# A change to a kernel

A Trainium2 kernel in raw Bass. Each change is traced through the code before it is run; then its result is given, and at the end why.

## The inputs

From the reference program:

~~~python
kernel_name = 'mk_vit_tower_postln_d1_tok_img1024_r4_6b3ebd'
~~~

The reference program's inputs, by name, type and shape:

~~~text
x: float32 [16, 3, 96, 96]
L0_tok_W_lin: float32 [256, 768]
L0_tok_b_lin: float32 [256]
L0_tok_class_token: float32 [1, 1, 256]
L0_tok_position_embeddings: float32 [1, 37, 256]
L0_attn_Wq: float32 [256, 1024]
L0_attn_Wk: float32 [256, 1024]
L0_attn_Wv: float32 [256, 512]
L0_attn_Wa: float32 [256, 8]
L0_attn_Wb: float32 [256, 8]
L0_attn_Wg: float32 [256, 512]
L0_attn_Wo: float32 [512, 256]
L0_attn_A_log: float32 [8]
L0_attn_dt_bias: float32 [8]
L0_attn_conv_q: float32 [1024, 4]
L0_attn_conv_k: float32 [1024, 4]
L0_attn_conv_v: float32 [512, 4]
L0_attn_o_norm_w: float32 [64]
L0_ffn_weight_q: int8 [256, 256]
L0_ffn_weight_scale: float32 [256]
L0_ffn_bias: float32 [256]
~~~

## The kernel

This version passes the check below. Parts that the changes do not touch are left out, as marked.

~~~python
from contextlib import ExitStack
import numpy as np
import concourse.bass as bass
from concourse import mybir
F32 = mybir.dt.float32
BF16 = mybir.dt.bfloat16
I8 = mybir.dt.int8
I32 = mybir.dt.int32
ALU = mybir.AluOpType
ACT = mybir.ActivationFunctionType
AX = mybir.AxisListType
P = 128
NSEQ, T, TP = 16, 37, 40
SEAT = 64
NCP = NSEQ // 2
ROWS = SEAT + TP
NTOK = NSEQ * T
HSEQ = NSEQ // 2
HTOK = HSEQ * T
D = 256
DC = D // P
NF = 6
NPATCH = T - 1
HPATCH = HSEQ * NPATCH
H, KD, VD = 8, 128, 64
NPAIR = H // 2
KS = 4
BL = 10
NB = TP // BL
CW = NCP * TP
EPS_NORM2 = 1e-12
EPS_RMS = 1e-5
EPS_LN = 1e-5
EPS_Q = 1e-6
MAGIC = 12582912.0
LOWM, LOWU = BL // 2, BL // 2 - 1
LOWN = (LOWM - 1) * LOWU
HIGHN = (BL - LOWM) * (BL - 1)
NR = LOWN + HIGHN
TRI = 2 * BL
QCOL = 488
PARA = 32
XPW = KS - 1 + NSEQ * TP
NC = 5
WARM = 8
NT = 5
TAIL = NTOK - (NT - 1) * P
GROUPS = ((0, 1, 2), (3, 4))
LN_STEPS = tuple(2 * len(g) + 1 for g in GROUPS)
Q_STEPS = tuple(len(g) + 2 for g in GROUPS)
C_ID = 0
C_IDB = C_ID + P
C_ME = C_IDB + CW
C_MD = C_ME + TP
C_LOC = C_MD + TP
C_END = C_LOC + BL
ZEROED = NC + 2 + 4 + 1 + 6
def rows_of(n):
    return P if n < NT - 1 else TAIL
def group_of(n):
    return 0 if n < len(GROUPS[0]) else 1
def vit_layer(nc, xT, wlin, wq, wk, wv, wg, wab, wo, pos, vecs, taps, adt, onw, consts, sels, wffn, fvec, out):
    with ExitStack() as ctx:
        def sb(name, shape, dt=F32):
            return ctx.enter_context(nc.sbuf_tensor(name, shape, dt))
        def bank2(name):
            return ctx.enter_context(nc.psum_tensor(name, [P, 2, 512], F32))
        def sem(name):
            return ctx.enter_context(nc.semaphore(name))
# ... lines 70 to 73 left out
        vec_sb = sb("vec_sb", [P, 2, DC])
        tap_sb = sb("tap_sb", [P, NPAIR * NC * KS])
        wab_sb = sb("wab_sb", [P, DC, 2 * H])
        adt_sb = sb("adt_sb", [PARA + H, 2])
        onw_sb = sb("onw_sb", [P, 1])
        wk_sb = sb("wk_sb", [P, NPAIR, DC, 2 * KD])
        wq_sb = sb("wq_sb", [P, NPAIR, DC, 2 * KD])
        wv_sb = sb("wv_sb", [P, NPAIR, DC, 2 * VD])
        wg_sb = sb("wg_sb", [P, NPAIR, DC, 2 * VD])
        wo_sb = sb("wo_sb", [P, NPAIR, D])
        wf8 = sb("wf8", [P, DC * D // 4], I32)
        wf = sb("wf", [P, DC, D], BF16)
        fv_sb = sb("fv_sb", [P, 2, D])
        idb16 = sb("idb16", [P, P], BF16)
        hT = sb("hT", [P, DC, NTOK])
        clsp = sb("clsp", [P, DC])
        posb = sb("posb", [P, DC, NPATCH])
        ebeta = sb("ebeta", [ROWS, NCP * H])
        ebeta1 = sb("ebeta1", [ROWS, NCP * H])
        rbeta = sb("rbeta", [ROWS, NCP * H])
        beta = sb("beta", [ROWS, NCP, H])
        expA = sb("expA", [PARA + H, 1])
        negA = sb("negA", [PARA + H, 1])
        zabs, zexp, zln, zpos, zsp = [sb(n, [PARA + H, HTOK]) for n in ("zabs", "zexp", "zln", "zpos", "zsp")]
        alpha = sb("alpha", [PARA + H, CW])
        rest = [sb(f"rest{j}", [PARA + H, CW]) for j in range(2)]
        mid = sb("mid", [PARA + H, CW], BF16)
        parts = sb("parts", [ROWS, 2, CW], BF16)
        sel32 = sb("sel32", [ROWS, H * ROWS])
        sel = sb("sel", [ROWS, H * ROWS], BF16)
        xp = [sb(f"xp{c}", [P, XPW]) for c in range(NC)]
        conv = [sb(f"conv{c}", [P, NTOK]) for c in range(NC)]
        KQ = [sb(f"KQ{h}", [P, NSEQ, 2, TP]) for h in range(2)]
        qsq = [sb(f"qsq{h}", [P, NSEQ, TP]) for h in range(2)]
        vT = sb("vT", [P, NSEQ * SEAT])
        gateT = sb("gateT", [P, NPAIR, NTOK])
        dec = [sb(f"dec{h}", [ROWS, CW]) for h in range(2)]
        E = [[sb(f"E{p}{h}", [ROWS, NCP, 2, TP]) for h in range(2)] for p in range(2)]
        Xd = sb("Xd", [ROWS, 2, NCP, TP])
        xg = sb("xg", [ROWS, 2 * NCP, BL])
        xgd = sb("xgd", [ROWS, 2 * NCP, BL])
        xgc = sb("xgc", [ROWS, 2 * NCP, BL])
        n2r = sb("n2r", [ROWS, 2 * NCP])
        n2 = sb("n2", [ROWS, 2 * NCP])
        rk2 = sb("rk2", [ROWS, 2 * NCP])
        cs = sb("cs", [ROWS, 2 * NCP])
        kn = [sb(f"kn{p}", [ROWS, 2 * NCP]) for p in range(2)]
        eq = sb("eq", [ROWS, 2, 2, NCP])
        half_c = sb("half_c", [ROWS, 2 * NCP])
        mhalf_c = sb("mhalf_c", [P, NCP])
        spr = [sb(f"spr{h}", [ROWS, NCP, NR]) for h in range(2)]
        tri = sb("tri", [ROWS, 2, NCP, BL])
        tric = sb("tric", [ROWS, 2, NCP, BL])
        tmp = sb("tmp", [ROWS, 2, NCP, BL])
        T0 = [sb(f"T0{h}", [ROWS, NCP, TP]) for h in range(2)]
        ZP = [sb(f"ZP{h}", [ROWS, NCP, 2 * TP]) for h in range(2)]
        R = sb("R", [ROWS, NCP, 2, VD])
        y = [sb(f"y{h}", [ROWS, NCP, VD]) for h in range(2)]
        osb = [sb(f"osb{h}", [ROWS, NCP, VD]) for h in range(2)]
        osq = [sb(f"osq{h}", [ROWS, NCP, VD]) for h in range(2)]
        osum = [sb(f"osum{h}", [ROWS, NCP]) for h in range(2)]
# ... lines 135 to 137 left out
        OT = sb("OT", [P, NPAIR, NTOK])
        def tiles_in(flat, j=0):
            return flat[:, j * NT * D:(j + 1) * NT * D].rearrange("p (n d) -> p n d", d=D)
# ... lines 141 to 165 left out
        PA, PS, PR, PY = bank2("PA"), bank2("PS"), bank2("PR"), bank2("PY")
        PSN = PS[:, :, :].rearrange("p b n -> p (b n)").rearrange("p (n c) -> p n c", c=P)
        PYN = PY[:, :, :].rearrange("p b n -> p (b n)").rearrange("p (n c) -> p n c", c=P)
        SC = (PSN, PYN)
        PAN = PA[:, :, :].rearrange("p b n -> p (b n)").rearrange("p (n c) -> p n c", c=P)
        PX = [(PR[:, 0, :], PR[:, 1, :], PS[:, 0, :])[n // 2][0:rows_of(n), (n % 2) * D:(n % 2 + 1) * D] for n in range(NT)]
        PF = [(PY[:, 0, :], PY[:, 1, :], PS[:, 1, :])[n // 2][0:rows_of(n), (n % 2) * D:(n % 2 + 1) * D] for n in range(NT)]
        PQT = [PA[:, group_of(n), :].bitcast(BF16)[:, (n % 3) * DC * P:(n % 3 + 1) * DC * P]
               .rearrange("p (c t) -> p c t", c=DC)[:, :, 0:rows_of(n)] for n in range(NT)]
        small_loaded = sem("small_loaded")
        cst_loaded = sem("cst_loaded")
        sel_loaded = sem("sel_loaded")
        wk_loaded = [sem(f"wk_loaded{p}") for p in range(NPAIR)]
        wq_loaded = [sem(f"wq_loaded{p}") for p in range(NPAIR)]
        wv_loaded = [sem(f"wv_loaded{p}") for p in range(NPAIR)]
        wg_loaded = [sem(f"wg_loaded{p}") for p in range(NPAIR)]
        tail_loaded = sem("tail_loaded")
        patch_loaded = [sem(f"patch_loaded{j}") for j in range(NF)]
        late_patch_loaded = [sem(f"late_patch_loaded{j}") for j in range(NF)]
        zeroed = sem("zeroed")
        warm_zeroed = sem("warm_zeroed")
        patch_done = sem("patch_done")
        h_step = sem("h_step")
        beta_done = sem("beta_done")
        alphaz_done = sem("alphaz_done")
        beta_act = sem("beta_act")
        alpha_act = sem("alpha_act")
        alpha_dve = sem("alpha_dve")
        beta_dve = sem("beta_dve")
        parts_step = sem("parts_step")
        proj_done = [sem(f"proj_done{c}") for c in range(NC)]
        xp_copied = [sem(f"xp_copied{c}") for c in range(NC)]
        gate_done = sem("gate_done")
        gate_silu = sem("gate_silu")
        conv0_made = [sem(f"conv0_made{c}") for c in range(NC)]
        conv_tap = [sem(f"conv_tap{c}") for c in range(NC)]
        silu_done = [sem(f"silu_done{c}") for c in range(NC)]
        sq_done = sem("sq_done")
        qnorm_done = sem("qnorm_done")
        eq_made = sem("eq_made")
        vtrans_done = sem("vtrans_done")
        r_made = sem("r_made")
        spread_a_done = sem("spread_a_done")
        decay_scanned = sem("decay_scanned")
        scores_done = sem("scores_done")
        e_made = sem("e_made")
        xd_made = sem("xd_made")
        em_made = sem("em_made")
        blk_step = sem("blk_step")
        kn_made = sem("kn_made")
        xgc_made = sem("xgc_made")
        spread_made = sem("spread_made")
        rep_done = sem("rep_done")
        tri_step = sem("tri_step")
        t0_made = sem("t0_made")
        zp_done = sem("zp_done")
        zp_copied = sem("zp_copied")
        solve_done = sem("solve_done")
        y_made = sem("y_made")
        osb_made = sem("osb_made")
        osq_made = sem("osq_made")
        o_step = sem("o_step")
        onrm_made = sem("onrm_made")
        ogn_made = sem("ogn_made")
        otrans_done = sem("otrans_done")
        ot_made = sem("ot_made")
# ... lines 232 to 255 left out
        def _(sp):
# ... lines 257 to 278 left out
            sp.wait_ge(late_res_made, 2)
            sp.dma_start(out[4 * P:NTOK, :], res[0:TAIL, 4, :]).then_inc(stored, 16)
            sp.wait_ge(stored, 16 * 3)
        @block.gpsimd
        def _(gp):
            for c in range(NC):
                gp.memset(xp[c][:, :], 0.0).then_inc(zeroed, 1)
            gp.memset(alpha[:, :], 0.0).then_inc(zeroed, 1)
            gp.memset(parts[:, :, :], 0.0).then_inc(zeroed, 1)
            for h in range(2):
                gp.memset(KQ[h][:, :, :, T:], 0.0).then_inc(zeroed, 1)
                gp.memset(qsq[h][:, :, T:], 0.0).then_inc(zeroed, 1)
            gp.memset(vT[:, :].rearrange("p (n s) -> p n s", s=SEAT)[:, :, T:], 0.0).then_inc(zeroed, 1)
            gp.memset(half_c[:, :], 0.5).then_inc(zeroed, 1)
            gp.memset(mhalf_c[:, :], -0.5).then_inc(zeroed, 1)
            gp.memset(ones[:, :], 1.0).then_inc(zeroed, 1)
            gp.memset(mv1[:, :, :], 0.0).then_inc(zeroed, 1)
            gp.memset(mv2[:, :, :], 0.0).then_inc(zeroed, 1)
            gp.memset(amax[:, :], 1.0).then_inc(zeroed, 1)
            gp.wait_ge(cst_loaded, 16)
            gp.wait_ge(zeroed, ZEROED)
            def own_block(h, v):
                gp.wait_ge(e_made, 2 * v + h + 1)
                if v > 0:
                    gp.wait_ge(blk_step, 6 * (v - 1) + 1)
                gp.tensor_tensor(Xd[:, h, :, :], E[v % 2][h][:, :, 0, :], mask_d.unsqueeze(1).broadcast_to([ROWS, NCP, TP]),
                                 ALU.mult).then_inc(xd_made, 1)
            def off_diagonal(h, v):
                gp.wait_ge(xd_made, 2 * v + h + 1)
                gp.tensor_tensor(E[v % 2][h][:, :, 0, :], E[v % 2][h][:, :, 0, :], mask_e.unsqueeze(1).broadcast_to([ROWS, NCP, TP]),
                                 ALU.mult).then_inc(em_made, 1)
            def k_norm(v):
                gp.wait_ge(blk_step, 6 * v + 4)
                if v > 1:
                    gp.wait_ge(r_made, 2 * (v - 1))
                gp.tensor_tensor(kn[v % 2][:, :], n2[:, :], half_c[:, :], ALU.pow).then_inc(kn_made, 1)
            def o_scale(h, u):
                gp.wait_ge(o_step, 4 * u + 2 * h + 2)
                gp.tensor_tensor(onrm[h][:, :], omean[h][:, :], mhalf_c[0:ROWS, :], ALU.pow).then_inc(onrm_made, 1)
            def o_normed(h, u):
                gp.wait_ge(onrm_made, 2 * u + h + 1)
                gp.wait_ge(osb_made, 2 * u + h + 1)
                if u > 0:
                    gp.wait_ge(otrans_done, 2 * u)
                gp.tensor_tensor(ogn[:, :, h, :], osb[h][:, :, :], onrm[h][:, :].unsqueeze(2).broadcast_to([ROWS, NCP, VD]),
                                 ALU.mult).then_inc(ogn_made, 1)
            for u in range(-1, NPAIR):
                v = u + 1
                if v < NPAIR:
                    own_block(0, v)
                    own_block(1, v)
                if u > 0:
                    for h in range(2):
                        o_scale(h, u - 1)
                        o_normed(h, u - 1)
                if v < NPAIR:
                    k_norm(v)
                    off_diagonal(0, v)
                    off_diagonal(1, v)
            for h in range(2):
                o_scale(h, NPAIR - 1)
                o_normed(h, NPAIR - 1)
            gp.wait_ge(tail_loaded, 16 * 4)
            def deviation(g, norm):
                step, rs, made = ((ln1_step, rs1, rs1_made), (ln2_step, rs2, rs2_made))[norm]
                t = slice(GROUPS[g][0], GROUPS[g][-1] + 1)
                gp.wait_ge(step[g], LN_STEPS[g])
                gp.tensor_tensor(rs[:, t], ve[:, norm, t], mhalf_c[:, 0:len(GROUPS[g])], ALU.pow).then_inc(made, 1)
            def with_bias(n):
                gp.wait_ge(h1_made, n + 1)
                r = rows_of(n)
                gp.tensor_tensor(h1b[0:r, n, :], h1[0:r, n, :], fv_sb[0:r, 1, :], ALU.add).then_inc(h1b_made, 1)
            def residual(n):
                gp.wait_ge(scaled_made, n + 1)
                gp.wait_ge(h1b_made, n + 1)
                gp.tensor_tensor(x2[:, n, :], f2[:, n, :], h1b[:, n, :], ALU.add).then_inc(x2_made[0], 1)
            deviation(0, 0)
            deviation(1, 0)
            for n in range(NT):
                with_bias(n)
            for n in GROUPS[0]:
                residual(n)
            deviation(0, 1)
            deviation(1, 1)
        @block.scalar
        def _(act):
            act.dma_start(pos_sb[:, :, :], pos).then_inc(small_loaded, 16)
            act.dma_start(vec_sb[:, :, :], vecs).then_inc(small_loaded, 16)
            act.dma_start(wab_sb[:, :, :], wab).then_inc(small_loaded, 16)
            act.dma_start(adt_sb[:, :], adt).then_inc(small_loaded, 16)
            act.dma_start(tap_sb[:, :], taps).then_inc(small_loaded, 16)
            def copy_xp(c, w):
                if w > 0:
                    act.wait_ge(conv_tap[c], 3 * w)
                dst = xp[c][:, KS - 1:XPW].rearrange("p (n t) -> p n t", t=TP)
                for half in range(2):
                    act.wait_ge(proj_done[c], 2 * w + half + 1)
                    act.activation(dst[:, half * HSEQ:(half + 1) * HSEQ, 0:T],
                                   PA[:, half, 0:HTOK].rearrange("p (n t) -> p n t", t=T),
                                   ACT.Copy).then_inc(xp_copied[c], 1)
            def tap0(c, w):
                act.wait_ge(xp_copied[c], 2 * w + 2)
                if w > 0:
                    act.wait_ge(silu_done[c], w)
                j = (w * NC + c) * KS
                act.activation(conv[c][:, :].rearrange("p (n t) -> p n t", t=T),
                               xp[c][:, 0:NSEQ * TP].rearrange("p (n t) -> p n t", t=TP)[:, :, 0:T], ACT.Copy,
                               scale=tap_sb[:, j:j + 1]).then_inc(conv0_made[c], 1)
            def silu(c, w):
                act.wait_ge(conv_tap[c], 3 * w + 3)
                src = conv[c][:, :].rearrange("p (n t) -> p n t", t=T)
                if c < 4:
                    if w > 0:
                        act.wait_ge(scores_done, 2 * (w - 1) + c // 2 + 1)
                    dst = KQ[c // 2][:, :, c % 2, 0:T]
                else:
                    if w > 0:
                        act.wait_ge(vtrans_done, 2 * w)
                    dst = vT[:, :].rearrange("p (n s) -> p n s", s=SEAT)[:, :, 0:T]
                act.activation(dst, src, ACT.Silu).then_inc(silu_done[c], 1)
            def square_q(h, v):
                act.wait_ge(silu_done[2 * h + 1], v + 1)
                if v > 0:
                    act.wait_ge(qnorm_done, 2 * (v - 1) + h + 1)
                act.activation(qsq[h][:, :, 0:T], KQ[h][:, :, 1, 0:T], ACT.Square).then_inc(sq_done, 1)
            def gate(p):
                for half in range(2):
                    act.wait_ge(gate_done, 2 * p + half + 1)
                    act.activation(gateT[:, p, half * HTOK:(half + 1) * HTOK], PA[:, half, 0:HTOK],
                                   ACT.Silu).then_inc(gate_silu, 1)
            def copy_zp(h, half, u):
                act.wait_ge(zp_done, 4 * u + 2 * h + half + 1)
                n = slice(half * NCP // 2, (half + 1) * NCP // 2)
                act.activation(ZP[h][:, n, :], SC[h][0:ROWS, n, 0:2 * TP], ACT.Copy).then_inc(zp_copied, 1)
            def copy_o(h, u):
                act.wait_ge(solve_done, 8 * u + 6 + h + 1)
                if u > 0:
                    act.wait_ge(ogn_made, 2 * (u - 1) + h + 1)
                act.activation(osq[h][:, :, :].rearrange("p n v -> p (n v)"), PY[0:ROWS, h, :], ACT.Square).then_inc(osq_made, 1)
                act.activation(osb[h][:, :, :].rearrange("p n v -> p (n v)"), PY[0:ROWS, h, :], ACT.Copy).then_inc(osb_made, 1)
            def softplus():
                act.wait_ge(alphaz_done, 1)
                act.activation(zabs[:, :], PY[0:PARA + H, 0, 0:HTOK], ACT.Abs, bias=adt_sb[:, 1:2]).then_inc(alpha_act, 1)
                act.wait_ge(alpha_act, 2)
                act.activation(zexp[:, :], zabs[:, :], ACT.Exp, scale=-1.0).then_inc(alpha_act, 1)
                act.wait_ge(alpha_act, 3)
                act.activation(zln[:, :], zexp[:, :], ACT.Ln, bias=1.0).then_inc(alpha_act, 1)
            def exp_alpha():
                act.wait_ge(alpha_dve, 3)
                act.activation(alpha[:, :].rearrange("p (n t) -> p n t", t=TP)[:, :, 1:T],
                               zsp[:, :].rearrange("p (n t) -> p n t", t=T)[:, :, 1:T],
                               ACT.Exp, scale=negA[:, 0:1]).then_inc(alpha_act, 1)
            def exp_beta():
                act.wait_ge(beta_done, 1)
                act.activation(ebeta[:, :], PR[0:ROWS, 0, 0:NCP * H], ACT.Exp, scale=-1.0).then_inc(beta_act, 1)
            act.wait_ge(small_loaded, 16 * 5)
            act.activation(expA[:, :], adt_sb[:, 0:1], ACT.Exp).then_inc(alpha_act, 1)
            act.wait_ge(zeroed, ZEROED)
            copy_xp(0, 0)
            tap0(0, 0)
            softplus()
            copy_xp(1, 0)
            exp_alpha()
            tap0(1, 0)
            exp_beta()
            copy_xp(2, 0)
            tap0(2, 0)
            silu(0, 0)
            copy_xp(3, 0)
            tap0(3, 0)
            silu(1, 0)
            square_q(0, 0)
            silu(2, 0)
            for u in range(-1, NPAIR):
                v, w = u + 1, u + 2
                if u < 0:
                    copy_xp(0, w)
                    tap0(0, w)
                    silu(3, v)
                    square_q(1, v)
                    copy_xp(1, w)
                    tap0(1, w)
                else:
                    if w < NPAIR:
                        copy_xp(0, w)
                        tap0(0, w)
                    silu(4, u)
                    if w < NPAIR:
                        copy_xp(1, w)
                    for h in range(2):
                        copy_zp(h, 0, u)
                        copy_zp(h, 1, u)
                    if w < NPAIR:
                        tap0(1, w)
                if w < NPAIR:
                    silu(0, w)
                    copy_xp(2, w)
                    tap0(2, w)
                    silu(1, w)
                    square_q(0, w)
                    copy_xp(3, w)
                    tap0(3, w)
                    silu(2, w)
                if u >= 0:
                    gate(u)
                if v < NPAIR:
                    copy_xp(4, v)
                    tap0(4, v)
                if u >= 0:
                    copy_o(0, u)
                    copy_o(1, u)
                if w < NPAIR:
                    silu(3, w)
                    square_q(1, w)
            def norm1(n):
                act.wait_ge(nm1_made, group_of(n) + 1)
                r = rows_of(n)
                act.activation(h1[0:r, n, :], PX[n], ACT.Identity, bias=nm1[0:r, n:n + 1],
                               scale=rs1[0:r, n:n + 1]).then_inc(h1_made, 1)
            def rounded(n):
                g, r = group_of(n), rows_of(n)
                act.wait_ge(q_step[g], Q_STEPS[g])
                act.activation(hr[0:r, n, :], h1[0:r, n, :], ACT.Copy, bias=MAGIC, scale=rqs[0:r, n:n + 1]).then_inc(hr_made, 1)
            def integers(n):
                r = rows_of(n)
                act.wait_ge(hr_made, n + 1)
                act.activation(hq[0:r, n, :], hr[0:r, n, :], ACT.Copy, bias=-MAGIC).then_inc(hq_made, 1)
            def norm2(n):
                act.wait_ge(nmr_made, 1)
                act.activation(res[:, n, :], x2[:, n, :], ACT.Identity, bias=nmr[:, n:n + 1],
                               scale=rs2[:, n:n + 1]).then_inc(res_made, 1)
            for n in range(NT):
                norm1(n)
            rounded(0)
            rounded(1)
            integers(0)
            rounded(2)
# ... lines 516 to 524 left out
        def _(dve):
            dve.memset(warm[:, :], 0.0).then_inc(warm_zeroed, 1)
            dve.wait_ge(small_loaded, 16 * 5)
            for m in range(DC):
                dve.tensor_scalar(posb[:, m, :], pos_sb[:, m, 1:T], vec_sb[:, 0, m:m + 1], None, ALU.add).then_inc(h_step, 1)
            dve.tensor_tensor(clsp[:, :], vec_sb[:, 1, :], pos_sb[:, :, 0], ALU.add).then_inc(h_step, 1)
            dve.wait_ge(zeroed, ZEROED)
            dve.wait_ge(h_step, 3)
            hv = hT[:, :, :].rearrange("p c (n t) -> p c n t", t=T)
            for m in range(DC):
                dve.tensor_copy(hv[:, m, :, 0], clsp[:, m:m + 1].broadcast_to([P, NSEQ])).then_inc(h_step, 1)
            for half in range(2):
                for m in range(DC):
                    dve.wait_ge(patch_done, half * DC + m + 1)
                    src = (PA, PS)[m][:, half, 0:HPATCH].rearrange("p (n t) -> p n t", t=NPATCH)
                    dve.tensor_tensor(hv[:, m, half * HSEQ:(half + 1) * HSEQ, 1:T], src,
                                      posb[:, m:m + 1, :].broadcast_to([P, HSEQ, NPATCH]),
                                      ALU.add).then_inc(h_step, 1)
            def tap(c, j, w):
                if j == 1:
                    dve.wait_ge(conv0_made[c], w + 1)
                else:
                    dve.wait_ge(conv_tap[c], 3 * w + j - 1)
                i = (w * NC + c) * KS + j
                y_c = conv[c][:, :].rearrange("p (n t) -> p n t", t=T)
                dve.scalar_tensor_tensor(y_c, xp[c][:, j:j + NSEQ * TP].rearrange("p (n t) -> p n t", t=TP)[:, :, 0:T],
                                         tap_sb[:, i:i + 1], y_c, ALU.mult, ALU.add).then_inc(conv_tap[c], 1)
            def taps(c, w):
                for j in range(1, KS):
                    tap(c, j, w)
            def softplus_max():
                dve.wait_ge(alpha_act, 2)
                dve.tensor_scalar(zpos[:, :], PY[0:PARA + H, 0, 0:HTOK], adt_sb[:, 1:2], 0.0, ALU.add, ALU.max).then_inc(alpha_dve, 1)
            def softplus_sum():
                dve.wait_ge(alpha_act, 4)
                dve.wait_ge(alpha_dve, 2)
                dve.tensor_tensor(zsp[:, :], zln[:, :], zpos[:, :], ALU.add).then_inc(alpha_dve, 1)
            def make_beta():
                dve.wait_ge(beta_act, 1)
                dve.tensor_scalar(ebeta1[:, :], ebeta[:, :], 1.0, None, ALU.add).then_inc(beta_dve, 1)
                dve.wait_ge(beta_dve, 1)
                dve.reciprocal(rbeta[:, :], ebeta1[:, :]).then_inc(beta_dve, 1)
                dve.wait_ge(beta_dve, 2)
                dve.tensor_scalar(beta[:, :, :].rearrange("p n h -> p (n h)"), rbeta[:, :], 2.0, None, ALU.mult).then_inc(beta_dve, 1)
# ... lines 569 to 583 left out
            def scan(h, v):
                dve.wait_ge(spread_a_done, 2 * v + h + 1)
                if v > 0:
                    dve.wait_ge(e_made, 2 * (v - 1) + h + 1)
                dve.tensor_tensor_scan(dec[h][:, :], PR[0:ROWS, h, 0:CW], idb, 0.0,
                                       ALU.mult, ALU.add).then_inc(decay_scanned, 1)
            def decayed(h, v):
                dve.wait_ge(decay_scanned, 2 * v + h + 1)
                dve.wait_ge(scores_done, 2 * v + h + 1)
                if v > 1:
                    dve.wait_ge(zp_done, 4 * (v - 2) + 2 * h + 2)
                dve.tensor_tensor(E[v % 2][h][:, :, :, :], SC[h][0:ROWS, :, 0:2 * TP].rearrange("p n (x t) -> p n x t", t=TP),
                                  dec[h][:, :].rearrange("p (n t) -> p n t", t=TP).unsqueeze(2).broadcast_to([ROWS, NCP, 2, TP]),
                                  ALU.mult).then_inc(e_made, 1)
            def block_scales(v):
                b = 6 * v
                dve.wait_ge(xd_made, 2 * v + 2)
                dve.tensor_reduce(xg[:, :, :], Xd[:, :, :, :].rearrange("p h n (b m) -> p (h n) m b", m=BL),
                                  AX.X, ALU.add).then_inc(blk_step, 1)
                dve.wait_ge(blk_step, b + 1)
                dve.tensor_tensor(xgd[:, :, :], xg[:, :, :], place.unsqueeze(1).broadcast_to([ROWS, 2 * NCP, BL]),
                                  ALU.mult).then_inc(blk_step, 1)
                dve.wait_ge(blk_step, b + 2)
                dve.tensor_reduce(n2r[:, :], xgd[:, :, :], AX.X, ALU.add).then_inc(blk_step, 1)
                dve.wait_ge(blk_step, b + 3)
                if v > 0:
# ... lines 610 to 616 left out
            def scaled_block(v):
                dve.wait_ge(blk_step, 6 * v + 6)
                if v > 0:
                    dve.wait_ge(rep_done, 2 * v)
                dve.tensor_tensor(xgc[:, :, :], xg[:, :, :], cs[:, :].unsqueeze(2).broadcast_to([ROWS, 2 * NCP, BL]),
                                  ALU.mult).then_inc(xgc_made, 1)
# ... lines 623 to 633 left out
            def q_norm(v):
                dve.wait_ge(rep_done, 2 * v + 2)
                if v > 1:
                    dve.wait_ge(o_step, 4 * (v - 2) + 4)
                dve.tensor_scalar(eq[:, v % 2, :, :], PR[0:ROWS, :, QCOL:QCOL + NCP],
                                  EPS_NORM2, EPS_RMS, ALU.max, ALU.mult).then_inc(eq_made, 1)
            def sub_start(v):
                if v > 0:
                    dve.wait_ge(t0_made, 2 * v)
                dve.tensor_copy(tri[:, :, :, :].rearrange("p h n u -> p (h n) u"),
                                place.unsqueeze(1).broadcast_to([ROWS, 2 * NCP, BL])).then_inc(tri_step, 1)
            def sub_product(m, v):
                at = (m - 1) * LOWU if m < LOWM else LOWN + (m - LOWM) * (BL - 1)
                entries = PR[0:ROWS, :, 0:NCP * NR].rearrange("p h (n r) -> p h n r", r=NR)[:, :, :, at:at + m]
                dve.wait_ge(rep_done, 2 * v + 2)
                dve.wait_ge(tri_step, v * TRI + 2 * (BL - m) - 1)
                dve.tensor_tensor(tmp[:, :, :, 0:m], entries, tri[:, :, :, m:m + 1].broadcast_to([ROWS, 2, NCP, m]),
                                  ALU.mult).then_inc(tri_step, 1)
            def sub_difference(m, v):
                dve.wait_ge(tri_step, v * TRI + 2 * (BL - m))
                dve.tensor_tensor(tri[:, :, :, 0:m], tri[:, :, :, 0:m], tmp[:, :, :, 0:m], ALU.subtract).then_inc(tri_step, 1)
            def sub_end(v):
                dve.wait_ge(tri_step, v * TRI + TRI - 1)
                dve.tensor_tensor(tric[:, :, :, :].rearrange("p h n u -> p (h n) u"),
                                  tri[:, :, :, :].rearrange("p h n u -> p (h n) u"),
                                  cs[:, :].unsqueeze(2).broadcast_to([ROWS, 2 * NCP, BL]), ALU.mult).then_inc(tri_step, 1)
            def expand(h, v):
                dve.wait_ge(tri_step, v * TRI + TRI)
                if v > 0:
                    dve.wait_ge(zp_done, 4 * (v - 1) + 2 * h + 2)
                dve.tensor_tensor(T0[h][:, :, :].rearrange("p n (b u) -> p n b u", u=BL),
                                  tric[:, h, :, :].unsqueeze(2).broadcast_to([ROWS, NCP, NB, BL]),
                                  mask_d.rearrange("p (b u) -> p b u", u=BL).unsqueeze(1).broadcast_to([ROWS, NCP, NB, BL]),
                                  ALU.mult).then_inc(t0_made, 1)
            def rhs(half, v):
                dve.wait_ge(kn_made, v + 1)
                if v > 0:
                    dve.wait_ge(y_made, 6 * v)
                dve.wait_ge(vtrans_done, 2 * v + half + 1)
                n = slice(half * NCP // 2, (half + 1) * NCP // 2)
                dve.tensor_tensor(R[:, n, :, :], PAN[0:ROWS, n, :].rearrange("p n (h v) -> p n h v", h=2),
                                  kn[v % 2][:, :].rearrange("p (h n) -> p n h", h=2)[:, n, :].unsqueeze(3).broadcast_to([ROWS, NCP // 2, 2, VD]),
                                  ALU.mult).then_inc(r_made, 1)
            def y_round(h, j, u):
                dve.wait_ge(solve_done, 8 * u + 2 * j + h + 1)
                dve.tensor_tensor(y[h][:, :, :], R[:, :, h, :],
                                  PY[0:ROWS, h, :].rearrange("p (n v) -> p n v", v=VD),
                                  ALU.subtract).then_inc(y_made, 1)
            def o_norm(h, u):
                dve.wait_ge(osq_made, 2 * u + h + 1)
                if u > 0:
                    dve.wait_ge(onrm_made, 2 * (u - 1) + h + 1)
                dve.tensor_reduce(osum[h][:, :], osq[h][:, :, :], AX.X, ALU.add).then_inc(o_step, 1)
                dve.wait_ge(o_step, 4 * u + 2 * h + 1)
                dve.wait_ge(eq_made, u + 1)
                dve.scalar_tensor_tensor(omean[h][:, :], osum[h][:, :], 1.0 / VD, eq[:, u % 2, h, :],
                                         ALU.mult, ALU.add).then_inc(o_step, 1)
            def gated(u):
                dve.wait_ge(otrans_done, 2 * u + 2)
                dve.wait_ge(gate_silu, 2 * u + 2)
                dve.tensor_tensor(OT[:, u, :].rearrange("p (n t) -> p n t", t=T),
                                  PA[:, :, :].rearrange("p b n -> p (b n)").rearrange("p (n s) -> p n s", s=SEAT)[:, :, 0:T],
                                  gateT[:, u, :].rearrange("p (n t) -> p n t", t=T), ALU.mult).then_inc(ot_made, 1)
            dve.wait_ge(alpha_act, 1)
            dve.tensor_scalar(negA[:, :], expA[:, :], -1.0, None, ALU.mult).then_inc(alpha_dve, 1)
            taps(0, 0)
            softplus_max()
            softplus_sum()
            taps(1, 0)
            make_beta()
            dve.wait_ge(cst_loaded, 16)
            taps(2, 0)
            taps(3, 0)
            def out_weights():
                dve.wait_ge(tail_loaded, 16 * 4)
                dve.tensor_scalar(wo_sb[:, :, :], wo_sb[:, :, :], onw_sb[:, 0:1], None, ALU.mult).then_inc(wo_ready, 1)
            def ffn_weights():
                dve.tensor_copy(wf[:, :, :].rearrange("p c n -> p (c n)"), wf8[:, :].bitcast(I8)).then_inc(ffn_weights_made, 1)
                dve.tensor_copy(idb16[:, :], ident).then_inc(ffn_weights_made, 1)
            for u in range(-1, NPAIR):
                v, w = u + 1, u + 2
                front, back, ahead = v < NPAIR, u >= 0, w < NPAIR
                if front:
                    scan(0, v)
                    scan(1, v)
                if back:
                    tap(4, 1, u)
                if front:
                    decayed(0, v)
                if back:
                    tap(4, 2, u)
                    tap(4, 3, u)
                if front:
                    decayed(1, v)
                if u > 0:
                    o_norm(0, u - 1)
                    o_norm(1, u - 1)
                if ahead:
                    tap(0, 1, w)
                    tap(0, 2, w)
                if front:
                    block_scales(v)
                    scaled_block(v)
                    spread(0, v)
                    spread(1, v)
                    sub_start(v)
                if back:
                    rhs(0, u)
                    rhs(1, u)
                if ahead:
                    tap(0, 3, w)
                    tap(1, 1, w)
                if u == -1:
                    split_alpha()
                if u == NPAIR - 1:
                    out_weights()
                    ffn_weights()
                if front:
                    q_norm(v)
                for m in range(BL - 1, 0, -1):
                    if front:
                        sub_product(m, v)
                    if ahead and m == 9: tap(1, 2, w)
                    if ahead and m == 7: tap(1, 3, w)
                    if ahead and m in (5, 4, 3): tap(2, 6 - m, w)
                    if front:
                        sub_difference(m, v)
                    if back and m in (8, 7, 6, 5, 4, 3):
                        y_round(m % 2, (8 - m) // 2, u)
                    if u > 0 and m == 7:
# ... lines 764 to 773 left out
            def bank_full(n):
                return min(n // 2 * 2 + 2, NT)
            def moments(g, norm, step):
                st, mv = ((st1, mv1), (st2, mv2))[norm]
                k = len(GROUPS[g])
                t = slice(GROUPS[g][0], GROUPS[g][-1] + 1)
                for i, n in enumerate(GROUPS[g]):
                    r = rows_of(n)
                    dve.wait_ge(step[g], i + 1)
                    dve.bn_aggr(mv[0:r, n, :], st[0:r, n, :]).then_inc(step[g], 1)
                dve.wait_ge(step[g], 2 * k)
                dve.tensor_scalar(ve[:, norm, t], mv[:, t, 1], EPS_LN, None, ALU.add).then_inc(step[g], 1)
            def stats(g):
                for n in GROUPS[g]:
                    r = rows_of(n)
                    dve.wait_ge(x1_done, bank_full(n))
                    dve.bn_stats(st1[0:r, n, :], PX[n]).then_inc(ln1_step[g], 1)
                moments(g, 0, ln1_step)
            def centre(g, mv, rs, nm, made, done):
                t = slice(GROUPS[g][0], GROUPS[g][-1] + 1)
                dve.wait_ge(made, g + 1)
                dve.scalar_tensor_tensor(nm[:, t], mv[:, t, 0], -1.0, rs[:, t], ALU.mult, ALU.mult).then_inc(done, 1)
# ... lines 796 to 805 left out
            def clip(g):
                for n in GROUPS[g]:
                    dve.wait_ge(qT_done, GROUPS[g][-1] + 1)
                    dve.tensor_scalar(hqT[:, n, :, 0:rows_of(n)], PQT[n], -128.0, 127.0, ALU.max, ALU.min).then_inc(hqT_made, 1)
            def scaled(g):
                for n in GROUPS[g]:
                    r = rows_of(n)
                    dve.wait_ge(ffn_done, min(bank_full(n), GROUPS[g][-1] + 1))
                    dve.scalar_tensor_tensor(f2[0:r, n, :], PF[n], qs[0:r, n:n + 1], fv_sb[0:r, 0, :],
                                             ALU.mult, ALU.mult).then_inc(scaled_made, 1)
            def residuals():
                for n in GROUPS[1]:
                    r = rows_of(n)
                    dve.wait_ge(scaled_made, n + 1)
                    dve.wait_ge(h1b_made, n + 1)
                    dve.tensor_tensor(x2[0:r, n, :], f2[0:r, n, :], h1b[0:r, n, :], ALU.add).then_inc(x2_made[1], 1)
            def stats2(g):
                for i, n in enumerate(GROUPS[g]):
                    r = rows_of(n)
                    dve.wait_ge(x2_made[g], i + 1)
                    dve.bn_stats(st2[0:r, n, :], x2[0:r, n, :]).then_inc(ln2_step[g], 1)
                moments(g, 1, ln2_step)
            def late_norm2():
                dve.wait_ge(rs2_made, 2)
                for n in GROUPS[1]:
                    r = rows_of(n)
                    dve.tensor_scalar(res[0:r, n, :], x2[0:r, n, :], mv2[0:r, n, 0:1], rs2[0:r, n:n + 1],
                                      ALU.subtract, ALU.mult).then_inc(late_res_made, 1)
# ... lines 834 to 849 left out
        def _(pe):
# ... lines 851 to 853 left out
            for half in range(2):
                for j in range(NF):
                    if half == 0:
                        pe.wait_ge(patch_loaded[j], 32)
                    else:
                        pe.wait_ge(late_patch_loaded[j], 16)
                    for m in range(DC):
# ... lines 861 to 865 left out
            def take(half, sem, value):
                if read[half] is not None:
                    pe.wait_ge(*read[half])
                read[half] = (sem, value)
            w_of = ((wk_sb, wk_loaded, 0), (wq_sb, wq_loaded, 0), (wk_sb, wk_loaded, 1), (wq_sb, wq_loaded, 1), (wv_sb, wv_loaded, 0))
            def project(c, w, halves=(0, 1)):
                wt, landed, h = w_of[c]
                pe.wait_ge(landed[w], 16)
                for half in halves:
                    take(half, xp_copied[c], 2 * w + half + 1)
                    for k in range(DC):
                        mm = pe.matmul(PA[:, half, 0:HTOK], wt[:, w, k, h * KD:(h + 1) * KD],
                                       hT[:, k, half * HTOK:(half + 1) * HTOK], start=(k == 0), stop=(k == DC - 1))
                    mm.then_inc(proj_done[c], 1)
            def gates(p, halves=(0, 1)):
                pe.wait_ge(wg_loaded[p], 16)
                for half in halves:
                    take(half, gate_silu, 2 * p + half + 1)
                    for k in range(DC):
                        mm = pe.matmul(PA[:, half, 0:HTOK], wg_sb[:, p, k, :],
                                       hT[:, k, half * HTOK:(half + 1) * HTOK], start=(k == 0), stop=(k == DC - 1))
                    mm.then_inc(gate_done, 1)
            def alpha_of():
                for par in range(2):
                    for c in range(DC):
                        mm = pe.matmul(PY[par * PARA:par * PARA + H, 0, 0:HTOK], wab_sb[:, c, 0:H],
                                       hT[:, c, :].rearrange("p (n x t) -> p n x t", x=2, t=T)[:, :, par, :],
                                       start=(c == 0), stop=(c == DC - 1))
                mm.then_inc(alphaz_done, 1)
            def beta_of():
                for n in range(NCP):
                    for s in range(2):
                        for c in range(DC):
                            at = (2 * n + s) * T
                            mm = pe.matmul(PR[s * SEAT:s * SEAT + T, 0, n * H:(n + 1) * H], hT[:, c, at:at + T], wab_sb[:, c, H:2 * H],
                                           start=(c == 0), stop=(c == DC - 1))
                mm.then_inc(beta_done, 1)
            def spread_alpha(h, v):
# ... lines 904 to 909 left out
                if v == 0:
                    n = PARA + H
                    mm = pe.matmul(PR[0:ROWS, h, 0:CW], sel32[0:n, at:at + ROWS], alpha[:, :], start=True, stop=True)
                else:
                    for j in range(2):
                        mm = pe.matmul(PR[0:ROWS, h, 0:CW], sel[:, at:at + ROWS], parts[:, j, :], start=(j == 0), stop=(j == 1))
                mm.then_inc(spread_a_done, 1)
            def scores(h, v):
# ... lines 918 to 921 left out
                if h == 1 and v > 1:
                    pe.wait_ge(osb_made, 2 * (v - 1))
                for n in range(NCP):
                    for s in range(2):
# ... lines 926 to 928 left out
            def q_norm(h, v):
                pe.wait_ge(sq_done, 2 * v + h + 1)
                pe.wait_ge(decay_scanned, 2 * v + h + 1)
                for n in range(NCP):
                    for s in range(2):
                        mm = pe.matmul(PR[s * SEAT:s * SEAT + TP, h, QCOL + n:QCOL + n + 1], qsq[h][:, 2 * n + s, :], ones[:, :],
                                       start=True, stop=True)
                mm.then_inc(qnorm_done, 1)
            def replicate(h, v):
                pe.wait_ge(spread_made, 4 * v + 2 * h + 2)
                pe.wait_ge(decay_scanned, 2 * v + h + 1)
                for s in range(2):
                    r = slice(s * SEAT, s * SEAT + TP)
                    mm = pe.matmul(PR[r, h, 0:NCP * NR], cst[r, C_MD:C_MD + TP],
                                   spr[h][r, :, :].rearrange("p n r -> p (n r)"), start=True, stop=True)
                mm.then_inc(rep_done, 1)
            def v_trans(v):
                pe.wait_ge(silu_done[4], v + 1)
                for half in range(2):
                    take(half, r_made, 2 * v + half + 1)
                    for n in range(half * NCP // 2, (half + 1) * NCP // 2):
                        mm = pe.transpose(PAN[0:ROWS, n, :], vT[:, n * P:n * P + ROWS], ident)
                    mm.then_inc(vtrans_done, 1)
            def zp(h, u):
                pe.wait_ge(t0_made, 2 * u + h + 1)
                pe.wait_ge(em_made, 2 * u + h + 1)
                if u + 1 < NPAIR:
                    pe.wait_ge(e_made, 2 * (u + 1) + h + 1)
                for half in range(2):
                    for n in range(half * NCP // 2, (half + 1) * NCP // 2):
                        for s in range(2):
                            r = slice(s * SEAT, s * SEAT + TP)
                            mm = pe.matmul(SC[h][r, n, 0:2 * TP], T0[h][r, n, :],
                                           E[u % 2][h][r, n, :, :].rearrange("p x t -> p (x t)"), start=True, stop=True)
                    mm.then_inc(zp_done, 1)
            def solve(h, j, u):
                if j == 0:
                    pe.wait_ge(zp_copied, 4 * u + 4)
                    pe.wait_ge(r_made, 2 * u + 2)
                    if u > 0:
                        pe.wait_ge(osb_made, 2 * (u - 1) + h + 1)
                else:
                    pe.wait_ge(y_made, 6 * u + 2 * (j - 1) + h + 1)
                at = TP if j == NB - 1 else 0
                for n in range(NCP):
                    for s in range(2):
                        r = slice(s * SEAT, s * SEAT + TP)
                        mm = pe.matmul(PY[r, h, n * VD:(n + 1) * VD], ZP[h][r, n, at:at + TP],
                                       y[h][r, n, :] if j else R[r, n, h, :], start=True, stop=True)
                mm.then_inc(solve_done, 1)
            def o_trans(u):
                pe.wait_ge(ogn_made, 2 * u + 2)
                for half in range(2):
                    take(half, ot_made, u + 1)
                    for n in range(half * NCP // 2, (half + 1) * NCP // 2):
                        mm = pe.transpose(PAN[:, n, 0:ROWS], ogn[:, n, :, :].rearrange("p h v -> p (h v)"), cst[0:ROWS, C_ID:C_ID + ROWS])
                    mm.then_inc(otrans_done, 1)
            def attn_out(n, pairs):
                t = slice(n * P, n * P + rows_of(n))
                last = n % 2 == 1 or n == NT - 1
                if 0 in pairs:
                    for c in range(DC):
                        pe.matmul(PX[n][:, c * P:(c + 1) * P], hT[:, c, t], ident, start=(c == 0 and n % 2 == 0), stop=False)
                for k in pairs:
                    mm = pe.matmul(PX[n], OT[:, k, t], wo_sb[:, k, :], start=False, stop=(k == NPAIR - 1 and last))
                return mm
            pe.wait_ge(small_loaded, 16 * 5)
            read[:] = [(h_step, 7), (h_step, 9)]
            project(0, 0)
            alpha_of()
            project(1, 0)
            beta_of()
            project(2, 0)
            project(3, 0)
            pe.wait_ge(cst_loaded, 16)
            pe.wait_ge(sel_loaded, 16)
            pe.wait_ge(alpha_act, 5)
            for u in range(-1, NPAIR):
                v, w = u + 1, u + 2
                front, back, ahead = v < NPAIR, u >= 0, w < NPAIR
                if u == 0:
                    pe.wait_ge(parts_step, 7)
                if front:
                    spread_alpha(0, v)
                    spread_alpha(1, v)
                    scores(0, v)
                if ahead:
                    project(0, w)
                if front:
                    scores(1, v)
                if ahead:
                    project(1, w)
                if back:
                    zp(0, u)
                    v_trans(u)
                    zp(1, u)
                if front:
                    q_norm(0, v)
                    q_norm(1, v)
                if ahead:
                    project(2, w)
                if front:
                    replicate(0, v)
                    replicate(1, v)
                if u == NPAIR - 1:
                    pe.wait_ge(wo_ready, 1)
                for j in range(NB):
                    for h in range(2):
                        if back:
                            solve(h, j, u)
                    if u > 0 and j == 0:
                        o_trans(u - 1)
                    if ahead and j in (1, 2):
                        project(3, w, (j - 1,))
                    if back and j in (2, 3):
                        gates(u, (j - 2,))
                    if u == NPAIR - 1 and j < NB - 1:
                        attn_out(j, range(u - 1))
                if front:
                    project(4, v)
                if u == NPAIR - 1:
                    attn_out(3, range(u - 1))
                    attn_out(4, range(u - 1))
                    pe.wait_ge(ot_made, u)
                    for n in range(NT):
                        attn_out(n, (u - 1,))
            o_trans(NPAIR - 1)
            pe.wait_ge(ot_made, NPAIR)
            for n in range(NT):
                attn_out(n, (NPAIR - 1,)).then_inc(x1_done, 1)
            def q_trans(n):
                r = rows_of(n)
                pe.wait_ge(hq_made, n + 1)
                for c in range(DC):
                    mm = pe.transpose(PQT[n][:, c, :], hq[0:r, n, c * P:(c + 1) * P], idb16[0:r, 0:r])
                mm.then_inc(qT_done, 1)
            def ffn(n):
                pe.wait_ge(hqT_made, n + 1)
                if n == 3:
                    pe.wait_ge(scaled_made, 3)
                for c in range(DC):
                    mm = pe.matmul(PF[n], hqT[:, n, c, 0:rows_of(n)], wf[:, c, :], start=(c == 0), stop=(c == DC - 1))
                mm.then_inc(ffn_done, 1)
# ... lines 1072 to 1077 left out
def constants():
# ... lines 1079 to 1085 left out
    c[:, C_IDB:C_IDB + CW] = np.tile((loc[:, None] == t[None]) & valid, (1, NCP))
# ... lines 1087 to 1090 left out
def selectors():
    c = np.zeros((ROWS, H, ROWS), np.float32)
    side = np.arange(ROWS) // SEAT
    for part in range(2):
        for par in range(2):
            for h in range(H):
                c[part * SEAT + par * PARA + h, h, :] = side == par
    return c.reshape(ROWS, H * ROWS)
def by_pair(w, width):
    return w.reshape(DC, P, NPAIR, width).transpose(2, 1, 0, 3)
def kernel(**inputs):
# ... lines 1102 to 1104 left out
    g = lambda n: a["L0_" + n]
    x = a["x"].reshape(NSEQ, 3, 6, 16, 6, 16).transpose(1, 3, 5, 0, 2, 4).reshape(NF, P, 2, HPATCH).transpose(2, 0, 1, 3)
    wlin = g("tok_W_lin").T.reshape(NF, P, D)
    pos = g("tok_position_embeddings")[0].T.reshape(DC, P, T).transpose(1, 0, 2)
    vecs = np.stack([g("tok_b_lin").reshape(DC, P).T, g("tok_class_token").reshape(DC, P).T], 1)
    ck = g("attn_conv_k").reshape(NPAIR, 2, KD, KS)
    cq = g("attn_conv_q").reshape(NPAIR, 2, KD, KS)
    cv = g("attn_conv_v").reshape(NPAIR, 2 * VD, KS)
    taps = np.stack([ck[:, 0], cq[:, 0], ck[:, 1], cq[:, 1], cv], 1)
    wab = np.concatenate([g("attn_Wa"), g("attn_Wb")], 1).reshape(DC, P, 2 * H).transpose(1, 0, 2)
# ... lines 1115 to 1131 left out
    args = [nc.dram_tensor(k, v.shape, mybir.dt.from_np(v.dtype), kind="ExternalInput").ap() for k, v in arrays.items()]
    out = nc.dram_tensor("out_rows", (NTOK, D), F32, kind="ExternalOutput").ap()
    vit_layer(nc, *args, out)
    r = run(nc, [arrays], core_ids=[0])
    return np.ascontiguousarray(r.results[0]["out_rows"].reshape(NSEQ, T, D))
~~~

## The check

Each version is built for the chip and then run in the instruction-level simulator with its race detector on. The run must end, and the outputs must be finite and agree with the reference within bounds. A version can fail by a data race, a semaphore race, a deadlock, NaN or inf, wrong values, a read of memory that it has not written, or a refusal by the build. The simulator fills memory that was never written with NaN and refuses most reads of bytes that still belong to an earlier tile. The race detector takes semaphore waits and drains, with what follows from them, as order. Queue order serves between TensorE's matmuls and transposes, except in the row-tile case below; on another engine it does not order a compute instruction's write after an earlier compute instruction's read, whatever the distance. It also counts as data races, when nothing orders them, two engines on one PSUM bank and 32-partition quadrant, reads included; two matmuls from different row tiles of one tiling mode into one bank and quadrant; and two Pool instructions in which different Q7 cores both read or both write the same 16 partitions, the cores being counted from each operand's start partition. A wait on an engine's compute instruction covers its earlier compute instructions. Most reads of SBUF or PSUM bytes last written under another tensor's name are refused, padding included.

## Change 1, to the kernel above

~~~diff
--- before.py
+++ after.py
@@ -103,6 +103,7 @@
         sel = sb("sel", [ROWS, H * ROWS], BF16)
         xp = [sb(f"xp{c}", [P, XPW]) for c in range(NC)]
         conv = [sb(f"conv{c}", [P, NTOK]) for c in range(NC)]
+        vpart = [sb(f"vpart{j}", [P, NTOK]) for j in range(1, KS)]
         KQ = [sb(f"KQ{h}", [P, NSEQ, 2, TP]) for h in range(2)]
         qsq = [sb(f"qsq{h}", [P, NSEQ, TP]) for h in range(2)]
         vT = sb("vT", [P, NSEQ * SEAT])
@@ -200,6 +201,7 @@
         conv0_made = [sem(f"conv0_made{c}") for c in range(NC)]
         conv_tap = [sem(f"conv_tap{c}") for c in range(NC)]
         silu_done = [sem(f"silu_done{c}") for c in range(NC)]
+        vpart_made = sem("vpart_made")
         sq_done = sem("sq_done")
         qnorm_done = sem("qnorm_done")
         eq_made = sem("eq_made")
@@ -307,6 +309,13 @@
                 gp.wait_ge(xd_made, 2 * v + h + 1)
                 gp.tensor_tensor(E[v % 2][h][:, :, 0, :], E[v % 2][h][:, :, 0, :], mask_e.unsqueeze(1).broadcast_to([ROWS, NCP, TP]),
                                  ALU.mult).then_inc(em_made, 1)
+            def v_sums(u):
+                gp.wait_ge(conv0_made[4], u + 1)
+                for j in range(1, KS):
+                    gp.wait_ge(vpart_made, 3 * u + j)
+                    if j > 1:
+                        gp.wait_ge(conv_tap[4], 3 * u + j - 1)
+                    gp.tensor_tensor(conv[4][:, :], conv[4][:, :], vpart[j - 1][:, :], ALU.add).then_inc(conv_tap[4], 1)
             def k_norm(v):
                 gp.wait_ge(blk_step, 6 * v + 4)
                 if v > 1:
@@ -327,6 +336,8 @@
                 if v < NPAIR:
                     own_block(0, v)
                     own_block(1, v)
+                if u >= 0:
+                    v_sums(u)
                 if u > 0:
                     for h in range(2):
                         o_scale(h, u - 1)
@@ -369,7 +380,10 @@
             act.dma_start(tap_sb[:, :], taps).then_inc(small_loaded, 16)
             def copy_xp(c, w):
                 if w > 0:
-                    act.wait_ge(conv_tap[c], 3 * w)
+                    if c < 4:
+                        act.wait_ge(conv_tap[c], 3 * w)
+                    else:
+                        act.wait_ge(vpart_made, 3 * w)
                 dst = xp[c][:, KS - 1:XPW].rearrange("p (n t) -> p n t", t=TP)
                 for half in range(2):
                     act.wait_ge(proj_done[c], 2 * w + half + 1)
@@ -384,6 +398,14 @@
                 act.activation(conv[c][:, :].rearrange("p (n t) -> p n t", t=T),
                                xp[c][:, 0:NSEQ * TP].rearrange("p (n t) -> p n t", t=TP)[:, :, 0:T], ACT.Copy,
                                scale=tap_sb[:, j:j + 1]).then_inc(conv0_made[c], 1)
+            def v_products(w):
+                for j in range(1, KS):
+                    if w > 0:
+                        act.wait_ge(conv_tap[4], 3 * (w - 1) + j)
+                    i = (w * NC + 4) * KS + j
+                    act.activation(vpart[j - 1][:, :].rearrange("p (n t) -> p n t", t=T),
+                                   xp[4][:, j:j + NSEQ * TP].rearrange("p (n t) -> p n t", t=TP)[:, :, 0:T], ACT.Copy,
+                                   scale=tap_sb[:, i:i + 1]).then_inc(vpart_made, 1)
             def silu(c, w):
                 act.wait_ge(conv_tap[c], 3 * w + 3)
                 src = conv[c][:, :].rearrange("p (n t) -> p n t", t=T)
@@ -462,7 +484,6 @@
                     if w < NPAIR:
                         copy_xp(0, w)
                         tap0(0, w)
-                    silu(4, u)
                     if w < NPAIR:
                         copy_xp(1, w)
                     for h in range(2):
@@ -470,6 +491,7 @@
                         copy_zp(h, 1, u)
                     if w < NPAIR:
                         tap0(1, w)
+                    silu(4, u)
                 if w < NPAIR:
                     silu(0, w)
                     copy_xp(2, w)
@@ -484,6 +506,7 @@
                 if v < NPAIR:
                     copy_xp(4, v)
                     tap0(4, v)
+                    v_products(v)
                 if u >= 0:
                     copy_o(0, u)
                     copy_o(1, u)
@@ -716,13 +739,8 @@
                 if front:
                     scan(0, v)
                     scan(1, v)
-                if back:
-                    tap(4, 1, u)
                 if front:
                     decayed(0, v)
-                if back:
-                    tap(4, 2, u)
-                    tap(4, 3, u)
                 if front:
                     decayed(1, v)
                 if u > 0:
@@ -1020,11 +1038,12 @@
                     project(1, w)
                 if back:
                     zp(0, u)
-                    v_trans(u)
                     zp(1, u)
                 if front:
                     q_norm(0, v)
                     q_norm(1, v)
+                if back:
+                    v_trans(u)
                 if ahead:
                     project(2, w)
                 if front:
~~~

### Trace

1. The hunks, in order.
 - Three SBUF buffers `vpart[0..2]`, `[P, 592]` fp32, are added.
 - A semaphore `vpart_made` is added.
 - Pool gains `v_sums(u)`: it reads and writes `conv[4]`, reads `vpart`, and increments `conv_tap[4]`. It is called after `own_block(1, v)` for u = 0..3.
 - `copy_xp(4, w)` on ACT waits on `vpart_made` in place of `conv_tap[4]`.
 - ACT gains `v_products(w)`, reading `xp[4]` and writing `vpart`. It runs after `tap0(4, v)`.
 - `silu(4, u)` on ACT moves behind the four `copy_zp` and `tap0(1, w)`.
 - DVE loses `tap(4, 1..3, u)`.
 - On PE, `v_trans(u)` moves from between `zp(0, u)` and `zp(1, u)` to behind both `q_norm` calls.

2. Space. `vpart` takes 3 × 592 × 4 = 7104 bytes per partition. The printed tensors come to about 167 KB, and the hidden ones prevent an exact total. No printed line shows a shortage against the roughly 208 KiB usable that the Trainium skill gives in "SBUF — State Buffer".

3. Operands of the new instructions. `v_sums` is an SBUF fp32 add on Pool from partition 0, so each core keeps its own partitions. `v_products` has the same form as `tap0` (`ACT.Copy`, `scale=tap_sb[:, i:i + 1]`). The index `i = (w * NC + 4) * KS + j` matches the removed tap. Each product fills all 592 columns before `gp.wait_ge(vpart_made, 3 * u + j)` lets Pool read it. The sum equals the old chain up to rounding.

4. Is `conv[4]` ordered? For u = 0, `v_sums` waits for `conv0_made[4] >= 1`. At j = 1 it waits for `vpart_made >= 1`; at j = 2 for `vpart_made >= 2` and `conv_tap[4] >= 1`; at j = 3 for 3 and 2. So the in-place adds are chained. `silu(4, 0)` waits for `conv_tap[4] >= 3`. `tap0(4, 1)` waits for `silu_done[4] >= 1` before it rewrites `conv[4]`. For u = 3 the values are 10 to 12 and 9 + 1, 9 + 2, with the same shape.

5. Are `vpart` and `xp[4]` reused safely? `v_products(1)` waits for `conv_tap[4] >= j`, which is the Pool read of product j of round 0. `copy_xp(4, 1)` waits for `vpart_made >= 3`. Those increments come from ACT's last read of `xp[4]`, and a wait on them also covers the earlier `tap0(4, 0)`. Each of the two semaphores now has one incrementing engine, so no wait can be met by a different increment.

6. Is there a cycle? Take u = 0.
 - Pool reaches `v_sums(0)` after `e_made >= 4`, which comes from `decayed(1, 1)`. That needs `scores(1, 1)`, issued by PE ahead of `zp`.
 - ACT's `copy_zp` needs `zp_done` up to 4. Both `zp` calls now precede `v_trans(0)`, so `silu(4, 0)` behind `copy_zp` is reachable.
 - `q_norm(1, 1)` needs `sq_done >= 4`, made at the end of ACT's iteration u = -1.
 - `v_trans(0)` then releases DVE's `rhs`, which lies ahead of `tap(0, 3, 2)`; ACT's `silu(0, 2)`, which needs that tap, is behind `silu(4, 0)`.
 No loop closes. At u = 3 there is no front or ahead work, and the chain is `zp`, `copy_zp`, `silu(4, 3)`, `v_trans(3)`.

7. Waits lost on DVE. `tap(4, 2, u)` waited on DVE's own `conv_tap[4]`, thereby covering `tap(4, 1, u)` and everything earlier on DVE. For u < 3, `dve.wait_ge(decay_scanned, 2 * v + h + 1)` in `decayed` covers the same instructions. At u = 3, `o_norm` carries `osq_made` and `onrm_made`, and `rhs` carries `y_made >= 18`, which covers the last reads of `R`. No gap appears here.

8. Waits lost on PE ahead of `zp(1, u)`. The moved `v_trans(u)` contained `pe.wait_ge(silu_done[4], v + 1)` and the `take` waits. Formerly these stood between `zp(0, u)` and `zp(1, u)`. `zp(1, u)` writes `SC[1]`, which is `PYN`, hence both banks of PY. Who last read PY? `copy_o(h, u - 1)` on ACT reads `PY[0:ROWS, h, :]` twice, for `osq` and for `osb`. Does anything still make PE wait for those reads?

9. Middle trips. For u = 1, PE issues `scores(1, 2)`, where `if h == 1 and v > 1: pe.wait_ge(osb_made, 2 * (v - 1))` gives `osb_made >= 2`, covering `copy_o(0..1, 0)`. For u = 2, `scores(1, 3)` waits for `osb_made >= 4`, covering round 1. For u = 0 there is no earlier `copy_o`. These trips are ordered.

10. The last trip, u = 3. Here v = 4, `front` is false, and no `scores` runs. The reads at stake are `copy_o(0, 2)` and `copy_o(1, 2)`, raising `osb_made` to 5 and 6. The waits of PE up to `zp(1, 3)`:
 - `zp` waits for `t0_made >= 8` and `em_made >= 8`. The `e_made` wait is skipped, since `u + 1 < NPAIR` is false.
 - `t0_made` 8 is DVE's `expand(1, 3)`, from DVE's iteration u = 2. The printed DVE work up to there takes `osq_made` only up to `o_norm(h, 1)`; `o_norm(h, 2)` is in iteration 3.
 - `em_made` 8 is Pool's `off_diagonal(1, 3)` of iteration 2, after `o_normed(1, 1)`. That needs `osb_made >= 4`, not 6.
 - `project(4, 3)` took `gate_silu` 6. On ACT that gate precedes `copy_xp(4, 3)`, `tap0(4, 3)`, `v_products(3)` and only then `copy_o`. It records `xp_copied[4]` for the next `take`, which is now in the later `v_trans(3)`.
 - `solve(h, 0, 3)` waits for `osb_made >= 5` and 6, but stands after `zp(1, 3)`.

 Formerly `silu_done[4] >= 4` came from an ACT instruction issued after `copy_o(1, 2)`, and so supplied the order.

11. Could the overlap be empty? `zp(1, 3)` writes rows 0–39 and 64–103, columns `n * 128` to `n * 128 + 79`, over both PY banks. `copy_o(h, 2)` reads rows 0–103 of those banks, the same bytes. On timing, ACT has four further instructions after `gate(2)` (two halves of `copy_xp`, `tap0`, and three products make six), while PE needs only `project(4, 3)` and `zp(0, 3)`. The new products delay `copy_o` further. The Trainium skill's "PSUM — Partial Sum Buffer" says that a TensorE write and a ScalarE read on one bank and quadrant are not arbitrated and must be guarded by a semaphore.

12. Left-out lines. DVE's hidden lines in the m-loop and the hidden part of `scores` cannot be read. A wait there for `osb_made` 6 before `expand(1, 3)` is not shown, and `scores` does not run at u = 3.

13. Weighing. Products, sums, buffer reuse and queue order hold. The forecast is a data race on PSUM: `zp(1, 3)` on TensorE writes PY with nothing printed ordering it after the reads of `copy_o(0, 2)` and `copy_o(1, 2)`. Corrupted `osq` or `osb` values could follow, but the race would be met first.

Verdict before the run: it fails with a data race (chance of passing: 7 in 100).

### Result

The version failed with a data race.

~~~text
PsumBankConflict: PSUM bank conflict (core 0): Activation READ(PY) and the earlier PE WRITE(PY) both use PSUM bank 6, partitions 0-31, and nothing orders them: the earlier instruction is PE instruction #989 and engine Activation is only synchronized with PE instructions through #966.
Prior Instruction I-2626 :  PE Matmult out=[dt.float32@PY_set+384:[[1024, 40], [1, 80]]] in=[dt.float32@E11_set+240:[[640, 40], [1, 80]], dt.float32@T01_set+120:[[320, 40], [1, 40]]] start_tensor_calc=True stop_tensor_calc=True tile_size=(64, 64) tile_position=(0, 0) 
Current Instruction I-596 : ACT Activation wait:S[ogn_made]>=3 out=[dt.float32@osq0_set:[[512, 104], [1, 512]]] in=[dt.float32@PY_set:[[1024, 104], [1, 512]], 0, 1, 0] func=ActivationFunctionType.Square  update:S[osq_made]++1
Prior Instruction Traceback:
  File
~~~

## Trying a fix

Step 10 found this fault. `E11` and `T01` place PE instruction #989 in `zp(1, 3)`, and `ogn_made` >= 3 makes the Activation read `copy_o(0, 2)`. PY bank 6 lacks the order that `silu_done[4]` formerly supplied; `osb_made` >= 6 on the last trip restores it.

~~~diff
--- before.py
+++ after.py
@@ -973,4 +973,6 @@
                 if u + 1 < NPAIR:
                     pe.wait_ge(e_made, 2 * (u + 1) + h + 1)
+                elif h == 1:
+                    pe.wait_ge(osb_made, 2 * u)
                 for half in range(2):
                     for n in range(half * NCP // 2, (half + 1) * NCP // 2):
~~~

At u = 3 the wait for `osb_made` 6 covers both reads in `copy_o(0, 2)` and `copy_o(1, 2)` before `zp(1, 3)` writes PY. Those copies need `solve` of round 2, `project(4, 3)` and `v_sums(2)`, none of which stands behind this `zp`, so no cycle closes. Earlier trips keep their wait in `scores`. The main remaining risk is another order lost with the moved calls, hidden behind the first fault or in left-out lines. Chance of passing: 85 in 100.

The patched version passed the check.

The run confirms that the race is gone and that no second fault met the check; the version was not run on a chip. This cures the fault: PE now waits for the reads of `copy_o(0, 2)` and `copy_o(1, 2)` before it writes. It orders slightly more than the rule asks, since the first half of `zp(1, 3)` touches only the bank that `copy_o(0, 2)` reads, for which 5 would do. The names `E11` and `T01` alone would also fit `zp(1, 1)`; that write comes before the `solve` of round 2, for which `copy_o(0, 2)` waits, so the unordered write is in `zp(1, 3)`. No hunk was tested alone.

## Why change 1 failed

The deciding rule is the one that the check prints: two engines on one PSUM bank and 32-partition quadrant need an order between them. The Trainium skill's "PSUM — Partial Sum Buffer" agrees, because the chip does not arbitrate such a pair.

Before the change, `v_trans(3)` stood ahead of `zp(1, 3)`, and its wait on `silu_done[4]` was met by `silu(4, 3)`, which followed `copy_o(1, 2)` in ACT's order. It guarded PY only by the way. On a chip the pair is unordered too: a collision can follow, or `osq` and `osb` can be taken from overwritten PY.

The trace in hindsight. Step 10 decided it, with step 8 asking the right question and step 9 showing why only the last trip is bare.

One false count: step 11 says "four further instructions", but the list is six: two halves of `copy_xp`, one `tap0`, three products.

Step 12 left open whether an unseen wait before `expand(1, 3)` supplies `osb_made` 6. The result settles that nothing hidden orders the reported pair. The closed doubts of steps 2 to 7 are consistent with the pass of the patched version, which keeps those hunks.

To carry over. When a block carrying semaphore waits is moved past another instruction on the same queue, list which earlier reads and writes of other engines those waits ordered before it. Then check every loop trip on which another guard stands in a skipped block, as on the last trip here with `scores`.
